# A change to a kernel

A Trainium2 kernel in raw Bass. Each change is traced through the code before it is run; then its result is given, and at the end why.

## The inputs

From the reference program:

~~~python
kernel_name = 'mk_adaln_ffn_d4_seqx_r4_d091f4'
~~~

The reference program's inputs, by name, type and shape:

~~~text
x: float32 [8, 512, 256]
cond_1024: float32 [8, 256]
L0_cond_Wx: float32 [256, 256]
L0_cond_Wh: float32 [256, 256]
L0_ffn_clip_x: float32 [1]
L0_ffn_clip_down: float32 [1]
L0_ffn_w_gate: float32 [704, 256]
L0_ffn_w_up: float32 [704, 256]
L0_ffn_w_down: float32 [256, 704]
L1_cond_W_z: float32 [256, 256]
L1_cond_U_z: float32 [256, 256]
L1_cond_C_z: float32 [256, 256]
L1_cond_b_z: float32 [256]
L1_cond_W_r: float32 [256, 256]
L1_cond_U_r: float32 [256, 256]
L1_cond_C_r: float32 [256, 256]
L1_cond_b_r: float32 [256]
L1_cond_W: float32 [256, 256]
L1_cond_U: float32 [256, 256]
L1_cond_C: float32 [256, 256]
L1_cond_b: float32 [256]
L1_ffn_Wg: float32 [256, 8]
L1_ffn_W1: float32 [8, 256, 512]
L1_ffn_b1: float32 [8, 512]
L1_ffn_W2: float32 [8, 512, 256]
L1_ffn_b2: float32 [8, 256]
L2_cond_Wx: float32 [256, 256]
L2_cond_Wh: float32 [256, 256]
L2_cond_b: float32 [256]
L2_ffn_ln_g: float32 [256]
L2_ffn_ln_b: float32 [256]
L2_ffn_Wr: float32 [256, 7]
L2_ffn_W1: float32 [7, 256, 1024]
L2_ffn_W3: float32 [7, 256, 1024]
L2_ffn_W2: float32 [7, 1024, 256]
L2_ffn_W1s: float32 [256, 1024]
L2_ffn_W3s: float32 [256, 1024]
L2_ffn_W2s: float32 [1024, 256]
L3_cond_Wx: float32 [256, 1024]
L3_cond_Wh: float32 [256, 1024]
L3_cond_b: float32 [1024]
L3_ffn_Wg: float32 [256, 16]
L3_ffn_bg: float32 [16]
L3_ffn_w1: float32 [16, 256, 256]
L3_ffn_b1: float32 [16, 1]
L3_ffn_w2: float32 [16, 256, 256]
L3_ffn_b2: float32 [16, 1]
L3_ffn_w3: float32 [16, 256, 256]
L3_ffn_b3: float32 [16, 1]
~~~

## The kernel

This version passes the check below. Parts that the changes do not touch are left out, as marked.

~~~python
from contextlib import ExitStack
import concourse.bass as bass
from concourse import mybir
F32 = mybir.dt.float32
BF16 = mybir.dt.bfloat16
F16 = mybir.dt.float16
U32 = mybir.dt.uint32
ALU = mybir.AluOpType
ACT = mybir.ActivationFunctionType
AX_X = mybir.AxisListType.X
RMAX = bass.bass_isa.ReduceOp.max
P = 128
B, T, D = 8, 512, 256
N = B * T
KC = D // P
GROUP = 512
GROUPS = N // GROUP
TILES = GROUP // P
NT = N // P
ROUND = 12582912.0
QMAX = 127.0
class Chain:
    def __init__(self, eng, sem, base=0):
        self.eng, self.sem, self.base, self.n = eng, sem, base, 0
    def link(self, ins):
        self.n += 1
        ins.then_inc(self.sem, 1)
        self.eng.wait_ge(self.sem, self.base + self.n)
def carry(eng, passed):
    eng.sem_inc(passed, 1)
def chunks(w):
    return w.rearrange("(k p) n -> p k n", p=P)
# ... lines 33 to 36 left out
PARTS = 2
TOP = 14
def find_scale(nc, ch, w, col, exponent, amax, amax_all):
    nc.vector.tensor_reduce(col[:, 0:1], w, AX_X, ALU.max, apply_absolute_value=True).then_inc(amax, 1)
    ch.eng.wait_ge(amax_all, 1)
# ... lines 42 to 45 left out
    ch.link(nc.vector.reciprocal(col[:, 2:3], col[:, 3:4]))
def all_max(nc, pool, col, amax, amax_all):
    pool.wait_ge(amax, 1)
    nc.gpsimd.partition_all_reduce(col[:, 1:2], col[:, 0:1], P, RMAX).then_inc(amax_all, 1)
def hinted_loop(nc, eng, n):
    return nc.Fori(0, n, engines=bass.OrderedEngineSet([eng.engine]), hint_back_edge=True)
def scale_register(nc, name, value):
    reg = nc.scalar.alloc_register(name)
    nc.scalar.load(reg, value[0:1, :].bitcast(U32))
    return reg
def split_weights(nc, ch, w, scale, parts, done):
    ch.link(nc.vector.tensor_scalar(w, w, scale, None, ALU.mult))
    ch.link(nc.vector.tensor_copy(parts[:, 0], w))
    nc.vector.tensor_tensor(parts[:, 1], w, parts[:, 0], ALU.subtract).then_inc(done, 1)
def recurrent(nc, out, w, cols, state):
    for part in reversed(range(PARTS)):
        for k in reversed(range(KC)):
# ... lines 63 to 69 stand in the diff
    HALF = COLS // 2
    with ExitStack() as ctx:
        def sb(n, s, d=F32):
            return ctx.enter_context(nc.sbuf_tensor(f"{name}_{n}", s, d))
        pre = [[ctx.enter_context(nc.psum_tensor(f"{name}_pre{p}{o}", [P, KC, HALF], F32)) for o in range(2)]
               for p in range(2)]
        ring = sb("ring", [P, 2, KC, COLS])
        wx, wh = sb("wx", [P, KC, D]), sb("wh", [P, KC, D])
        col, exponent = sb("col", [P, 4]), sb("exponent", [P, 1], U32)
        wp = sb("wp", [P, PARTS, KC, D], F16)
        hi, lo = sb("hi", [P, KC, B], F16), sb("lo", [P, KC, B], F16)
        bias_sb = sb("bias", [P, KC])
        (loaded, amax, amax_all, scaled, split, dve_c, pre_ready, hi_ready, lo_ready, h_ready, ring_free) = (
            sem(f"{name}_{n}") for n in ("loaded", "amax", "amax_all", "scaled", "split", "dve_c", "pre_ready",
                                         "hi_ready", "lo_ready", "h_ready", "ring_free"))
        n_loads = 3 + before + (bias is not None)
# ... lines 86 to 91 stand in the diff
            sp.dma_start(wx[:], chunks(Wx)).then_inc(loaded, 16)
            sp.dma_start(wh[:], chunks(Wh)).then_inc(loaded, 16)
# ... lines 94 to 99 stand in the diff
        @block.tensor
        def _(pe):
            def project(p, base, piece):
                o, m, k = piece
                out = pre[p][o][:, m, :]
                first = (m, k) == (0, 0)
                if k < KC:
                    x = xT[:, k, bass.ds(base, COLS)].rearrange("p (s o b) -> p o s b", o=2, b=B)[:, o]
                    nc.tensor.matmul(out, wx[:, k, m * P:(m + 1) * P], x, start=first, stop=False,
                                     skip_group_check=True)
                else:
                    nc.tensor.matmul(out, ident[:], bias_sb[:, m:m + 1].broadcast_to([P, HALF]),
                                     start=first, stop=False, skip_group_check=True)
# ... lines 113 to 133 left out
        def _(act):
# ... lines 135 to 137 left out
            with hinted_loop(nc, act, PAIRS) as i:
                for p in range(2):
                    act.wait_ge(ring_free, i * 2 + (p + 1))
                    for s in range(STEPS):
                        c0, at = s // 2 * B, s * B
                        act.wait_ge(pre_ready, i * (2 * STEPS) + (p * STEPS + s + 1))
                        src = pre[p][s % 2][:, :, c0:c0 + B]
                        nc.scalar.activation(hi[:], src, ACT.Tanh, scale=back).then_inc(hi_ready, 1)
                        nc.scalar.activation(ring[:, p, :, at:at + B], src, ACT.Tanh,
                                             scale=back).then_inc(h_ready, 1)
        @block.vector
        def _(dve):
            dve.wait_ge(loaded, 16 * n_loads)
            ch = Chain(dve, dve_c)
            find_scale(nc, ch, wh.rearrange("p k n -> p (k n)"), col, exponent, amax, amax_all)
            if bias is not None:
# ... lines 154 to 173 stand in the diff
    PAIRS = T // (2 * STEPS)
# ... lines 175 to 180 stand in the diff
        def bank(n):
            return ctx.enter_context(nc.psum_tensor(f"l3_{n}", [P, 4, COLS], F32))
        pre_ifg = [[bank(f"ifg{p}{m}") for m in range(KC)] for p in range(2)]
        pre_o = [[bank(f"o{p}{m}") for m in range(KC)] for p in range(2)]
        ring = sb("ring", [P, 2, KC, COLS])
        wx, wh = sb("wx", [P, KC, 4 * D]), sb("wh", [P, KC, 4 * D])
        wp = sb("wp", [P, PARTS, KC, 4 * D], F16)
        col, exponent = sb("col", [P, 4]), sb("exponent", [P, 1], U32)
# ... lines 189 to 195 stand in the diff
        names = ("loaded", "b_loaded", "amax", "amax_all", "scaled", "split", "dve_c", "dve_b")
        (loaded, b_loaded, amax, amax_all, scaled, split, dve_c, dve_b) = (sem(f"l3_{n}") for n in names)
        names = ("ifg_pre", "o_pre", "if_done", "g_done", "o_done", "tc_done", "fresh_done", "cell_ready",
                 "hi_ready", "h_ready", "lo_ready")
        (ifg_pre, o_pre, if_done, g_done, o_done, tc_done, fresh_done, cell_ready, hi_ready, h_ready,
         lo_ready) = ([sem(f"l3_{n}{m}") for m in range(KC)] for n in names)
        pieces = [(g, m, k) for g in range(4) for m in range(KC) for k in range(KC + 1)]
        block = ctx.enter_context(nc.Block())
        @block.sync
        def _(sp):
            sp.dma_start(brow[:], bias.unsqueeze(0).broadcast_to([THIRD * 3, 4 * D])).then_inc(b_loaded, 16)
            sp.dma_start(wx[:], chunks(Wx)).then_inc(loaded, 16)
            sp.dma_start(wh[:], chunks(Wh)).then_inc(loaded, 16)
            sp.dma_start(ring[:, 1, :, COLS - B:], chunks(h0)).then_inc(loaded, 16)
        @block.tensor
        def _(pe):
            def cols(g, m):
                return slice((GATES[g] * KC + m) * P, (GATES[g] * KC + m + 1) * P)
            def sums(p, g, m):
                return pre_o[p][m][:, 0, :] if g == O_ else pre_ifg[p][m][:, g, :]
            def project(p, base, piece):
                g, m, k = piece
                out = sums(p, g, m)
                first = k == 0 and g in (I_, O_)
                if k < KC:
                    nc.tensor.matmul(out, wx[:, k, cols(g, m)], xT[:, k, bass.ds(base, COLS)],
                                     start=first, stop=False, skip_group_check=True)
                else:
                    nc.tensor.matmul(out, b3[:, cols(g, m)], ones[:], start=first, stop=False,
                                     skip_group_check=True)
            pe.wait_ge(scaled, 1)
            for piece in pieces:
                project(0, 0, piece)
            pe.wait_ge(split, 1)
            for i in range(PAIRS):
                for p in range(2):
                    for s in range(STEPS):
                        at = s * B
                        q = i * (2 * STEPS) + (p * STEPS + s)
# ... lines 235 to 261 stand in the diff
                            for piece in pieces[s * len(pieces) // STEPS:(s + 1) * len(pieces) // STEPS]:
                                project(1 - p, i * (2 * COLS) + (p + 1) * COLS, piece)
        @block.gpsimd
        def _(pool):
            all_max(nc, pool, col, amax, amax_all)
        @block.scalar
        def _(act):
            act.preload_act_table(ACT.Sigmoid)
            act.wait_ge(scaled, 1)
            back = scale_register(nc, "l3_back", col[:, 3:4])
            for i in range(PAIRS):
                for p in range(2):
                    for s in range(STEPS):
                        at = s * B
                        q = i * (2 * STEPS) + (p * STEPS + s)
                        for m in range(KC):
                            act.wait_ge(ifg_pre[m], q + 1)
                            nc.scalar.activation(s_if[m][:], pre_ifg[p][m][:, I_:F_ + 1, at:at + B], ACT.Sigmoid,
                                                 scale=back).then_inc(if_done[m], 1)
                            nc.scalar.activation(s_g[m][:], pre_ifg[p][m][:, G_, at:at + B], ACT.Tanh,
                                                 scale=back).then_inc(g_done[m], 1)
                        for m in range(KC):
                            act.wait_ge(o_pre[m], q + 1)
                            nc.scalar.activation(s_o[m][:], pre_o[p][m][:, 0, at:at + B], ACT.Sigmoid,
                                                 scale=back).then_inc(o_done[m], 1)
                            act.wait_ge(cell_ready[m], q + 2)
                            nc.scalar.activation(tc[m][:], cell[m][:], ACT.Tanh).then_inc(tc_done[m], 1)
        @block.vector
        def _(dve):
            for m in range(KC):
                nc.vector.memset(cell[m][:], 0.0).then_inc(cell_ready[m], 1)
            split_bias(nc, dve, dve_b, b_loaded, brow, b_part, b3, ones)
            dve.wait_ge(loaded, 48)
            ch = Chain(dve, dve_c)
            find_scale(nc, ch, wh.rearrange("p k n -> p (k n)"), col, exponent, amax, amax_all)
# ... lines 297 to 302 stand in the diff
                dve.wait_ge(hi_ready[m], 1)
                nc.vector.tensor_tensor(lo[1][:, m], last, hi[1][:, m], ALU.subtract).then_inc(lo_ready[m], 1)
            for i in range(PAIRS):
                for p in range(2):
                    for s in range(STEPS):
                        q = i * (2 * STEPS) + (p * STEPS + s)
                        j = s % 2
                        for m in range(KC):
                            dve.wait_ge(cell_ready[m], q + 1)
                            dve.wait_ge(if_done[m], q + 1)
                            nc.vector.tensor_tensor(fc[m][:], s_if[m][:, F_], cell[m][:], ALU.mult)
                            dve.wait_ge(g_done[m], q + 1)
                            nc.vector.tensor_tensor(ig[m][:], s_if[m][:, I_], s_g[m][:],
                                                    ALU.mult).then_inc(fresh_done[m], 1)
                            dve.wait_ge(fresh_done[m], q + 1)
                            nc.vector.tensor_tensor(cell[m][:], fc[m][:], ig[m][:],
                                                    ALU.add).then_inc(cell_ready[m], 1)
                        for m in range(KC):
                            this = ring[:, p, m, s * B:(s + 1) * B]
                            dve.wait_ge(o_done[m], q + 1)
                            dve.wait_ge(tc_done[m], q + 1)
# ... lines 324 to 336 stand in the diff
    FULL = F // P
    with ExitStack() as ctx:
        def sb(n, s, d=F32):
            return ctx.enter_context(nc.sbuf_tensor(f"l0f_{n}", s, d))
# ... lines 341 to 369 stand in the diff
            @block.gpsimd
            def _(pool):
                nc.gpsimd.tensor_copy(identb[:], ident[:]).then_inc(idb, 1)
                pool.wait_ge(amax, 1)
# ... lines 374 to 402 stand in the diff
                    nc.vector.tensor_copy(wuT[:, k, 0:F], tps[2 + k][:, 0:F])
                for c in range(FC):
                    nc.vector.tensor_copy(wdT[0:SZ[c], c, :], tps[4 + c // 3][0:SZ[c], (c % 3) * D:(c % 3 + 1) * D])
# ... lines 406 to 412 stand in the diff
                            last = nc.tensor.transpose(tps[2 * j + k][:, c * P:c * P + SZ[c]],
                                                       qb[key][0:SZ[c], c, k * P:(k + 1) * P],
                                                       identb[0:SZ[c], 0:SZ[c]])
                        last.then_inc(turned, 1)
                for c in range(FC):
                    for k in range(KC):
                        last = nc.tensor.transpose(
                            tps[4 + c // 3][0:SZ[c], (c % 3) * D + k * P:(c % 3) * D + (k + 1) * P],
                            qb["d"][:, k, c * P:c * P + SZ[c]], identb[:])
                    if c % 3 == 2 or c == FC - 1:
                        last.then_inc(turned, 1)
        with ExitStack() as inner:
            xq = inner.enter_context(nc.sbuf_tensor("l0u_xq", [P, KC, N], BF16))
            sig = inner.enter_context(nc.sbuf_tensor("l0u_sig", [P, 2, GROUP], F32))
            silu = inner.enter_context(nc.sbuf_tensor("l0u_silu", [P, 2, GROUP], F32))
            gb = [inner.enter_context(nc.psum_tensor(f"l0u_g{j}", [P, GROUP], F32)) for j in range(2)]
            ub = [inner.enter_context(nc.psum_tensor(f"l0u_u{j}", [P, GROUP], F32)) for j in range(2)]
            dve_c, xq_ready, banks_free, gu_ready, sig_ready, silu_done, h_done = (
                sem(f"l0u_{n}") for n in ("dve_c", "xq_ready", "banks_free", "gu_ready", "sig_ready",
# ... lines 432 to 434 left out
            def _(dve):
# ... lines 436 to 443 left out
                for k in range(KC):
# ... lines 445 to 447 left out
                    nc.vector.tensor_scalar(xq[:, k, :], x, -QMAX - 1.0, None, ALU.max).then_inc(xq_ready, 1)
                dve.nop().then_inc(banks_free, 2)
                with dve.Fori(0, GROUPS) as g:
                    for c in range(FC):
# ... lines 452 to 461 left out
                        nc.vector.tensor_reduce(amax_h[:, c, bass.ds(g, 1)], h, AX_X, ALU.max,
                                                apply_absolute_value=True).then_inc(banks_free, 1)
# ... lines 464 to 477 left out
            def _(act):
                act.preload_act_table(ACT.Sigmoid)
                with act.Fori(0, GROUPS) as g:
                    for c in range(FC):
                        j = c % 2
                        act.wait_ge(gu_ready, g * FC + (c + 1))
                        nc.scalar.activation(sig[:, j], gb[j][:], ACT.Sigmoid,
                                             scale=s_g[:, c:c + 1]).then_inc(sig_ready, 1)
        with ExitStack() as inner:
# ... lines 487 to 490 left out
            dve_c, amax, amax_all, minus, clipped, hq_ready, o_ready, dve_d, out_done = (
                sem(f"l0d_{n}") for n in ("dve_c", "amax", "amax_all", "minus", "clipped", "hq_ready", "o_ready",
# ... lines 493 to 495 left out
            def _(act):
                act.wait_ge(minus, 1)
                with act.Fori(0, GROUPS // 2) as g2:
                    for j in range(2):
                        act.wait_ge(clipped, g2 * 2 + (j + 1))
                        h = hbuf[:, :, bass.ds((g2 * 2 + j) * GROUP, GROUP)]
                        nc.scalar.activation(hq[:, j], h, ACT.Identity, bias=down_by[:, 0:1]).then_inc(hq_ready, 1)
            @block.gpsimd
            def _(pool):
                pool.wait_ge(amax, 1)
                nc.gpsimd.partition_all_reduce(scratch[:, 5:6], scratch[:, 4:5], P, RMAX).then_inc(amax_all, 1)
            @block.vector
            def _(dve):
                nc.vector.memset(down_by[:], -ROUND).then_inc(minus, 1)
                ch = Chain(dve, dve_c)
                nc.vector.tensor_reduce(scratch[:, 4:5], amax_h[:], mybir.AxisListType.XY, ALU.max).then_inc(amax, 1)
                dve.wait_ge(amax_all, 1)
# ... lines 513 to 550 left out
        last = nc.vector.max(top[:, t, :], scores[:, t, :])
# ... lines 552 to 554 left out
        last = nc.vector.max_index(idx[:, t, :], top[:, t, :], scores[:, t, :])
# ... lines 556 to 561 left out
def layer1(nc, sem, xT, ident, condT, W, U, C, bias, Wg, experts, gathers):
    STEPS = 16
    COLS = STEPS * B
# ... lines 565 to 567 left out
    CT = CHUNK // P
# ... lines 569 to 572 left out
    PAIRS = 2 * CT
    NTILE = PAIRS + E - 1
    ROWS = NTILE * P
    THIRD = 32
    WIDE = 4 * B
# ... lines 578 to 606 left out
        for g, shift in ((slot - 2, POS), (slot - 1, 0)):
# ... lines 608 to 622 left out
    with ExitStack() as ctx:
        def sb(n, s, d=F32):
            return ctx.enter_context(nc.sbuf_tensor(f"l1_{n}", s, d))
        def ps(n, s):
            return ctx.enter_context(nc.psum_tensor(f"l1_ps_{n}", s, F32))
# ... lines 628 to 631 left out
        ring = sb("ring", [P, 2, KC, COLS])
# ... lines 633 to 640 left out
        rh, kept, fresh = (sb(n, [P, KC, B]) for n in ("rh", "kept", "fresh"))
        hi_w, lo_w, rh_hi_w, rh_lo_w = (sb(n, [P, KC, WIDE], F16) for n in ("hi", "lo", "rh_hi", "rh_lo"))
        hi, lo, rh_hi, rh_lo = (t[:, :, 0:B] for t in (hi_w, lo_w, rh_hi_w, rh_lo_w))
# ... lines 644 to 651 left out
        tot, run, before, off = (sb(n, [P, E, PAIRS]) for n in ("tot", "run", "before", "off"))
# ... lines 653 to 659 left out
        rows = [sb(f"rows{j}", [P, D]) for j in range(2)]
# ... lines 661 to 667 left out
        (loaded, amax, amax_all, scaled, split, dve_c, v_zero, v_cond, v_pre, v_ready, r_pre, z_pre, hh_pre, r_done,
         zc_done, hh_done, rh_hi_ready, rh_done, rh_lo_ready, fresh_done, hi_ready, h_ready,
         lo_ready) = (sem(f"l1_{n}") for n in names)
# ... lines 671 to 674 left out
        (f_loaded, consts, zero_ready, zeroed, c_ready, scores_pre, exp_in, expd, dve_d, masked, rank_pre, placed,
         tile_known, turn_pre, send_ready, turned, rowsT_ready, h_pre, hid_ready, y_pre, y_done, gated,
         back_pre, rank_read, x_ready, passed, passed_d) = (sem(f"l1_{n}") for n in names)
        rows_in, stored = ([sem(f"l1_{n}{j}") for j in range(2)] for n in ("rows_in", "stored"))
# ... lines 679 to 681 left out
        def sums(g, p):
            return pre_z[p] if g == 1 else pre_rh[p][:, g // 2]
        @block.sync
        def _(sp):
            sp.dma_start(cond_sb[:], chunks(condT)).then_inc(loaded, 16)
            for g in range(NG):
                sp.dma_start(u[:, g], chunks(U[g])).then_inc(loaded, 16)
                sp.dma_start(w[:, g], chunks(W[g])).then_inc(loaded, 16)
                sp.dma_start(c_w[:, g], chunks(C[g])).then_inc(loaded, 16)
                sp.dma_start(bias_row[:, g], bias[g].unsqueeze(0).broadcast_to([3 * THIRD, D])).then_inc(loaded, 16)
            sp.dma_start(wg[:], chunks(Wg)).then_inc(f_loaded, 16)
# ... lines 693 to 696 left out
            def load(g, n):
                m = g * NTILE + n
                if m >= 2:
                    sp.wait_ge(turned, m - 1)
# ... lines 701 to 718 left out
        def _(pool):
# ... lines 720 to 732 left out
            def weights(m):
# ... lines 734 to 781 left out
        def _(pe):
            def project(p, base, piece):
                g, m, k = piece
                out = sums(g, p)[:, m, :]
                first = (m, k) == (0, 0) and g < 2
# ... lines 787 to 792 left out
            def recur(g, p, at, state):
                n = min(WIDE, COLS - at)
                for m in range(KC):
                    last = recurrent(nc, sums(g, p)[:, m, at:at + n], up[g], slice(m * P, (m + 1) * P),
                                     state[:, :, 0:n])
                return last
# ... lines 799 to 897 left out
            for slot in range(NCH + 2):
                for s in range(SLOT):
                    q = slot * SLOT + s
                    p, at = q // STEPS % 2, q % STEPS * B
# ... lines 902 to 921 left out
        def _(act):
            def relu(g, n, c):
# ... lines 924 to 927 left out
                nc.scalar.activation(hid[:, m % 2, c, :], h_ps[c % 2][:, 0:P], ACT.Relu,
                                     bias=wbuf[m % 3][:, AT_B1 + c:AT_B1 + c + 1]).then_inc(hid_ready, 1)
# ... lines 930 to 950 left out
            for slot in range(NCH + 2):
                for s in range(SLOT):
                    q = slot * SLOT + s
                    p, at = q // STEPS % 2, q % STEPS * B
                    if q < T:
                        act.wait_ge(r_pre, q + 1)
                        nc.scalar.activation(r[:], sums(0, p)[:, :, at:at + B], ACT.Sigmoid,
                                             scale=forth).then_inc(r_done, 1)
                        act.wait_ge(z_pre, q + 1)
                        nc.scalar.activation(z[:], sums(1, p)[:, :, at:at + B], ACT.Sigmoid, scale=forth)
                        nc.scalar.activation(zc[:], sums(1, p)[:, :, at:at + B], ACT.Sigmoid,
                                             scale=minus).then_inc(zc_done, 1)
                    ffn(slot, 2 * s)
                    if q < T:
                        act.wait_ge(hh_pre, q + 1)
                        nc.scalar.activation(hh[:], sums(2, p)[:, :, at:at + B], ACT.Tanh,
                                             scale=forth).then_inc(hh_done, 1)
                    ffn(slot, 2 * s + 1)
        @block.vector
        def _(dve):
# ... lines 971 to 1076 left out
            nc.vector.tensor_reduce(col[:, 0:1], u.rearrange("p g k n -> p (g k n)"), AX_X, ALU.max,
                                    apply_absolute_value=True).then_inc(amax, 1)
# ... lines 1079 to 1084 left out
            for j in range(3):
                at = slice(j * THIRD, j * THIRD + B)
# ... lines 1087 to 1096 left out
            scale = col[0:3 * THIRD, 2:3]
# ... lines 1098 to 1102 left out
            for j in range(3):
                ch.link(nc.vector.tensor_copy(v_part[j][:], vrow[:]))
                at = slice(j * THIRD, j * THIRD + B)
# ... lines 1106 to 1148 left out
def layer2_scan(nc, sem, xT, cT, ident, hN, scores, Wx, Wh, bias, h0, Wr, ln_g, ln_b,
                shared_w, FC):
    STEPS = 32
    COLS = STEPS * B
    NCH = T // STEPS
    CT = COLS // P
# ... lines 1155 to 1174 left out
    with ExitStack() as ctx:
        def sb(n, s, d=F32):
            return ctx.enter_context(nc.sbuf_tensor(f"l2_{n}", s, d))
        def ps(n, s):
            return ctx.enter_context(nc.psum_tensor(f"l2_ps_{n}", s, F32))
        pre = [[ps(f"pre{p}{o}", [P, KC, HALF]) for o in range(2)] for p in range(2)]
        ring = sb("ring", [P, 2, KC, COLS])
        wx, wh = sb("wx", [P, KC, D]), sb("wh", [P, KC, D])
        col, exponent = sb("col", [P, 4]), sb("exponent", [P, 1], U32)
        wp = sb("wp", [P, PARTS, KC, D], F16)
        hi, lo = sb("hi", [P, KC, B], F16), sb("lo", [P, KC, B], F16)
        bias_sb = sb("bias", [P, KC])
        stage, rows, hT = sb("stage", [P, KC, COLS]), sb("rows", [P, CT, D]), sb("hT", [P, KC, COLS])
# ... lines 1188 to 1422 left out
def l2_ffn(nc, sem, xT, cT, ident, hN, scores, shared_w, first_f, out, a):
    W1, W3, W2 = a["L2_ffn_W1"], a["L2_ffn_W3"], a["L2_ffn_W2"]
    E, _, F = W1.shape
    FC = F // P
    E8 = 8
    CAP = -(-5 * (4 * 512) * 2 // (4 * E))
    ROWS = E * CAP
    RT = 6
    RP = CAP // RT
    HALF = CAP // 2
    WIDE = 512
# ... lines 1434 to 1440 left out
    with ExitStack() as ctx:
        def sb(n, s, d=F32):
            return ctx.enter_context(nc.sbuf_tensor(f"l2f_{n}", s, d))
# ... lines 1444 to 1454 left out
        with ExitStack() as inner:
            def sb(n, s, d=F32):
                return inner.enter_context(nc.sbuf_tensor(f"l2r_{n}", s, d))
            def ps(n, s):
                return inner.enter_context(nc.psum_tensor(f"l2r_ps_{n}", s, F32))
            JE = 2 * E8
            iota_e, first = sb("iota_e", [P, E8]), sb("first", [P, E8])
# ... lines 1462 to 1468 left out
            tot, run, before, off = (sb(n, [P, JE, NT]) for n in ("tot", "run", "before", "off"))
# ... lines 1470 to 1642 left out
        with ExitStack() as inner:
            def sb(n, s, d=F32):
                return inner.enter_context(nc.sbuf_tensor(f"l2e_{n}", s, d))
            def ps(n, s):
                return inner.enter_context(nc.psum_tensor(f"l2e_ps_{n}", s, F32))
            rows, rowsT = sb("rows", [RP, 2, RT, D]), sb("rowsT", [P, 2, KC, CAP])
# ... lines 1649 to 1751 left out
        with ExitStack() as inner:
            def sb(n, s, d=F32):
                return inner.enter_context(nc.sbuf_tensor(f"l2c_{n}", s, d))
            def ps(n, s):
                return inner.enter_context(nc.psum_tensor(f"l2c_ps_{n}", s, F32))
# ... lines 1757 to 1843 left out
def l3_ffn(nc, sem, cT, ident, out, a):
# ... lines 1845 to 1848 left out
    PAIRS = B // 2
# ... lines 1850 to 1852 left out
    with ExitStack() as ctx:
        def sb(n, s, d=F32):
            return ctx.enter_context(nc.sbuf_tensor(f"l3f_{n}", s, d))
# ... lines 1856 to 1859 left out
        def load(sp, e):
            for tile, w in ((w1, w1d), (w2, w2d), (w3, w3d)):
                sp.dma_start(tile[:, e % 3], chunks(w[e])).then_inc(s_w[e % 3], 16)
        with ExitStack() as inner:
            def sb(n, s, d=F32):
                return inner.enter_context(nc.sbuf_tensor(f"l3r_{n}", s, d))
            def ps(n, s):
                return inner.enter_context(nc.psum_tensor(f"l3r_ps_{n}", s, F32))
            wg, wg_pad, bg_sb = sb("wg", [P, KC, E]), sb("wg_pad", [P, KC, B, B, E]), sb("bg", [P, 1])
            rows = sb("rows", [P, 2, TILES, D])
# ... lines 1870 to 1879 left out
            (loaded, zero, consts, padded, turned, copied, scores_pre, dve_c, exp_in, expd, found,
             tv_pre) = (sem(f"l3r_{n}") for n in names)
            rows_out = [sem(f"l3r_rows_out{p}") for p in range(2)]
            block = inner.enter_context(nc.Block())
            @block.sync
            def _(sp):
                sp.dma_start(wg[:], chunks(Wg)).then_inc(loaded, 16)
# ... lines 1887 to 1906 left out
            def _(pe):
                def turn(g):
                    for t in range(TILES):
# ... lines 1910 to 1914 left out
                        if t % 2 == 1:
                            last.then_inc(turned, 1)
# ... lines 1917 to 1929 left out
                nc.tensor.transpose(v_ps[:], vals.rearrange("p c k -> p (c k)"), ident[:]).then_inc(tv_pre, 1)
            @block.scalar
            def _(act):
                act.preload_act_table(ACT.Exp)
                for g in range(GROUPS):
# ... lines 1935 to 1940 left out
                    for h in range(2):
                        act.wait_ge(turned, g * 2 + h + 1)
# ... lines 1943 to 1978 left out
        with ExitStack() as inner:
            def sb(n, s, d=F32):
                return inner.enter_context(nc.sbuf_tensor(f"l3e_{n}", s, d))
            def ps(n, s):
                return inner.enter_context(nc.psum_tensor(f"l3e_ps_{n}", s, F32))
# ... lines 1984 to 1990 left out
            (turned, gotT_ready, h1_pre, h1_ready, h2_pre, h2_ready, y_pre, res_ready,
             passed) = (sem(f"l3e_{n}") for n in names)
            s_got = [sem(f"l3e_got{p}") for p in range(3)]
            added = [sem(f"l3e_added{p}") for p in range(2)]
# ... lines 1995 to 1997 left out
            def _(sp):
                for e in range(3, E):
                    sp.wait_ge(y_pre, (e - 2) * PAIRS)
                    load(sp, e)
            @block.gpsimd
            def _(pool):
                def gather(e):
                    if e >= 3:
                        pool.wait_ge(turned, e - 2)
                    for q in range(PAIRS):
                        nc.gpsimd.indirect_dma_start(
                            out=got[:, e % 3, q, :], out_offset=None, in_=c_rows,
                            in_offset=bass.IndirectOffsetOnAxis(ap=place[:, e, q:q + 1], axis=0),
                            bounds_check=N - 1, oob_is_err=False).then_inc(s_got[e % 3], 16)
                def scatter(e):
                    pool.wait_ge(res_ready, e * PAIRS + PAIRS)
# ... lines 2014 to 2031 left out
            def _(pe):
                def turn(e):
# ... lines 2034 to 2038 left out
                    last.then_inc(turned, 1)
# ... lines 2040 to 2080 left out
            def _(dve):
                def take(e):
                    dve.wait_ge(turned, e + 1)
# ... lines 2084 to 2086 left out
                def finish(e):
                    if e >= 2:
                        dve.wait_ge(added[e % 2], e // 2 * MOVED)
                    for q in range(PAIRS):
                        dve.wait_ge(y_pre, e * PAIRS + (q + 1))
# ... lines 2092 to 2101 left out
def constants(nc, sem, ident, xT, xT_dram, pad):
    ready, loaded = sem("ident_ready"), sem("x_loaded")
    with nc.Block() as block:
        @block.gpsimd
        def _(pool):
            nc.gpsimd.memset(ident[:], 0.0).then_inc(ready, 1)
            nc.gpsimd.memset(xT[:, :, N:N + pad], 0.0).then_inc(ready, 1)
# ... lines 2109 to 2113 left out
        def _(sp):
            sp.dma_start(xT[:, :, 0:N], chunks(xT_dram)).then_inc(loaded, 16)
            sp.wait_ge(loaded, 16)
def run_stage(nc, stage, *args):
    with ExitStack() as ctx:
        used = []
        def sem(name):
            used.append(ctx.enter_context(nc.semaphore(name)))
            return used[-1]
        stage(nc, sem, *args)
        with nc.Block() as block:
            @block.sync
            def _(sp):
                for s in used:
                    sp.sem_clear(s)
def split_bias(nc, dve, done, b_loaded, brow, b_part, b3, ones):
    third = b3.shape[0] // 3
    ch = Chain(dve, done)
# ... lines 2132 to 2134 left out
    for j in range(3):
        ch.link(nc.vector.tensor_copy(b_part[j][:], brow[:]))
        rows = slice(j * third, j * third + 1)
        last = nc.vector.tensor_copy(b3[rows], b_part[j][rows])
        if j < 2:
            last = nc.vector.tensor_tensor(brow[:], brow[:], b_part[j][:], ALU.subtract)
        ch.link(last)
def program(nc, a, out):
    PAD = 32 * B
    with ExitStack() as ctx:
        ident = ctx.enter_context(nc.sbuf_tensor("ident", [P, P], F32))
        xT = ctx.enter_context(nc.sbuf_tensor("x_T", [P, KC, N + PAD], F32))
# ... lines 2147 to 2155 stand in the diff
                  [a["L1_cond_C_r"], a["L1_cond_C_z"], a["L1_cond_C"]],
                  [a["L1_cond_b_r"], a["L1_cond_b_z"], a["L1_cond_b"]],
                  a["L1_ffn_Wg"], a["L1_ffn_experts"], gathers)
        with ExitStack() as inner:
            hN = inner.enter_context(nc.sbuf_tensor("h_rows", [P, NT, D], F32))
            scores = inner.enter_context(nc.sbuf_tensor("scores", [P, NT, 8], F32))
            F = a["L2_ffn_W1s"].shape[1]
            shared_w = [(inner.enter_context(nc.sbuf_tensor(f"shared_{n}", shape, F32)), a[f"L2_ffn_W{n}s"])
                        for n, shape in (("1", [P, KC, F]), ("3", [P, KC, F]), ("2", [P, F // P, D]))]
            run_stage(nc, layer2_scan, xT, cT, ident, hN, scores, a["L2_cond_Wx"], a["L2_cond_Wh"],
                      a["L2_cond_b"], a["condT"], a["L2_ffn_Wr"], a["L2_ffn_ln_g"], a["L2_ffn_ln_b"], shared_w,
                      7)
            run_stage(nc, l2_ffn, xT, cT, ident, hN, scores, shared_w, 7, out, a)
        run_stage(nc, lstm_scan, xT, cT, ident, a["L3_cond_Wx"], a["L3_cond_Wh"], a["L3_cond_b"], a["condT"])
        run_stage(nc, l3_ffn, cT, ident, out, a)
# ... lines 2171 to 2186 left out
        np.repeat(b2, P, axis=0)], axis=1)
# ... lines 2188 to 2196 left out
~~~

## The check

Each version is built for the chip and then run in the instruction-level simulator with its race detector on. The run must end, and the outputs must be finite and agree with the reference within bounds. A version can fail by a data race, a semaphore race, a deadlock, NaN or inf, wrong values, a read of memory that it has not written, or a refusal by the build. The simulator fills memory that was never written with NaN and refuses most reads of bytes that still belong to an earlier tile.

## Change 1, to the kernel above

~~~diff
--- before.py
+++ after.py
@@ -63,7 +63,7 @@
             last = nc.tensor.matmul(out, w[:, part, k, cols], state[:, k], start=False, stop=True,
                                     skip_group_check=True)
     return last
-def tanh_scan(nc, sem, name, xT, cT, ident, Wx, Wh, bias, h0, before):
+def tanh_scan(nc, sem, name, xT, cT, ident, Wx, Wh, bias, h0, before, weights, quantized, scales, peaks):
     STEPS = 32
     COLS = STEPS * B
     PAIRS = T // (2 * STEPS)
@@ -86,6 +86,14 @@
         parts = KC + (bias is not None)
         pieces = [(o, m, k) for o in range(2) for m in range(KC) for k in range(parts)]
         shift = B if before else 0
+        F = weights["g"].shape[0]
+        FC, FULL, LAST = -(-F // P), F // P, F - (-(-F // P) - 1) * P
+        rows = {"g": sb("rows_g", [P, FC, D]), "u": sb("rows_u", [P, FC, D]), "d": sb("rows_d", [P, KC, F])}
+        inv = sb("inv", [P, 1])
+        q_loaded, q_done = sem(f"{name}_q_loaded"), sem(f"{name}_q_done")
+        ROW_TILES = [(key, c, LAST if c == FC - 1 else P) for key in "gu" for c in range(FC)]
+        ROW_TILES += [("d", c, P) for c in range(KC)]
+        PARTS_OF_ROW = 6
         block = ctx.enter_context(nc.Block())
         @block.sync
         def _(sp):
@@ -94,6 +102,11 @@
             sp.dma_start(ring[:, 1, :, COLS - B:], chunks(h0)).then_inc(loaded, 16)
             if before:
                 sp.dma_start(cT[:, :, 0:B], chunks(h0)).then_inc(loaded, 16)
+            for key in "gu":
+                sp.dma_start(rows[key][:, 0:FULL, :], weights[key][0:FULL * P, :].rearrange("(c p) n -> p c n", p=P)
+                             ).then_inc(q_loaded, 16)
+                sp.dma_start(rows[key][0:LAST, FC - 1, :], weights[key][(FC - 1) * P:F, :]).then_inc(q_loaded, 16)
+            sp.dma_start(rows["d"][:], chunks(weights["d"])).then_inc(q_loaded, 16)
             if bias is not None:
                 with nc.allow_non_contiguous_dma(reason="256 bias values"):
                     sp.dma_start(bias_sb[:], bias.rearrange("(k p) -> p k", p=P)).then_inc(loaded, 16)
@@ -154,20 +167,50 @@
                 ch.link(nc.vector.tensor_scalar(bias_sb[:], bias_sb[:], col[:, 2:3], None, ALU.mult))
             nc.vector.tensor_scalar(wx[:], wx[:], col[:, 2:3], None, ALU.mult).then_inc(scaled, 1)
             split_weights(nc, ch, wh[:], col[:, 2:3], wp, split)
+            def quantize(n):
+                key, c, used = ROW_TILES[n // PARTS_OF_ROW]
+                w, scale = rows[key][0:used, c, :], scales[key][0:used, c:c + 1]
+                dve.wait_ge(q_loaded, 16 * 5)
+                if n:
+                    dve.wait_ge(q_done, n)
+                part = n % PARTS_OF_ROW
+                if part == 0:
+                    nc.vector.tensor_reduce(scale, w, AX_X, ALU.max, apply_absolute_value=True).then_inc(q_done, 1)
+                if part == 1:
+                    nc.vector.tensor_scalar(scale, scale, 1.0 / QMAX, None, ALU.mult).then_inc(q_done, 1)
+                if part == 2:
+                    nc.vector.reciprocal(inv[0:used], scale).then_inc(q_done, 1)
+                if part == 3:
+                    nc.vector.tensor_scalar(w, w, inv[0:used], ROUND, ALU.mult, ALU.add).then_inc(q_done, 1)
+                if part == 4:
+                    nc.vector.tensor_scalar(w, w, -ROUND, QMAX, ALU.add, ALU.min).then_inc(q_done, 1)
+                if part == 5:
+                    nc.vector.tensor_scalar(quantized[key][0:used, c, :], w, -QMAX - 1.0, None,
+                                            ALU.max).then_inc(q_done, 1)
+            def peak(chunk, cols):
+                return nc.vector.tensor_reduce(peaks[:, chunk:chunk + 1], ring[:, chunk % 2, :, cols],
+                                               mybir.AxisListType.XY, ALU.max, apply_absolute_value=True)
             last = ring[:, 1, :, COLS - B:]
+            peak(2 * PAIRS + 1, slice(COLS - B, COLS))
             nc.vector.tensor_copy(hi[:], last).then_inc(hi_ready, 1)
             dve.wait_ge(hi_ready, 1)
             nc.vector.tensor_tensor(lo[:], last, hi[:], ALU.subtract).then_inc(lo_ready, 1)
             dve.nop().then_inc(ring_free, 2)
-            with hinted_loop(nc, dve, PAIRS) as i:
-                for p in range(2):
-                    for s in range(STEPS):
-                        at = s * B
-                        dve.wait_ge(h_ready, i * (2 * STEPS) + (p * STEPS + s + 1))
-                        nc.vector.tensor_tensor(lo[:], ring[:, p, :, at:at + B], hi[:],
-                                                ALU.subtract).then_inc(lo_ready, 1)
-                    nc.vector.tensor_copy(cT[:, :, bass.ds(i * (2 * COLS) + (p * COLS + shift), COLS)],
-                                          ring[:, p, :, :]).then_inc(ring_free, 1)
+            for chunk in range(2 * PAIRS):
+                p = chunk % 2
+                for s in range(STEPS):
+                    at = s * B
+                    q = chunk * STEPS + s
+                    dve.wait_ge(h_ready, q + 1)
+                    nc.vector.tensor_tensor(lo[:], ring[:, p, :, at:at + B], hi[:], ALU.subtract).then_inc(lo_ready, 1)
+                    if s == 1 and chunk:
+                        peak(chunk - 1, slice(0, COLS)).then_inc(ring_free, 1)
+                    elif s >= 4 and chunk and s < STEPS - 1:
+                        n = (chunk - 1) * (STEPS - 5) + s - 4
+                        if n < len(ROW_TILES) * PARTS_OF_ROW:
+                            quantize(n)
+                nc.vector.tensor_copy(cT[:, :, chunk * COLS + shift:(chunk + 1) * COLS + shift], ring[:, p, :, :])
+            peak(2 * PAIRS - 1, slice(0, COLS - shift if shift else COLS))
 def lstm_scan(nc, sem, xT, cT, ident, Wx, Wh, bias, h0):
     STEPS = 16
     COLS = STEPS * B
@@ -175,6 +218,7 @@
     I_, F_, G_, O_ = range(4)
     GATES = (0, 1, 3, 2)
     THIRD = 32
+    WIDE = 4 * B
     with ExitStack() as ctx:
         def sb(n, s, d=F32):
             return ctx.enter_context(nc.sbuf_tensor(f"l3_{n}", s, d))
@@ -189,7 +233,8 @@
         brow = sb("brow", [THIRD * 3, 4 * D])
         b_part = [sb(f"b_part{j}", [THIRD * 3, 4 * D], BF16) for j in range(3)]
         b3, ones = sb("b3", [THIRD * 3, 4 * D], BF16), sb("ones", [THIRD * 3, COLS], BF16)
-        hi, lo = ([sb(f"{n}{j}", [P, KC, B], F16) for j in range(2)] for n in ("hi", "lo"))
+        hi_w, lo_w = ([sb(f"{n}{j}", [P, KC, WIDE], F16) for j in range(2)] for n in ("hi", "lo"))
+        hi, lo = ([t[:, :, 0:B] for t in wide] for wide in (hi_w, lo_w))
         s_if = [sb(f"s_if{m}", [P, 2, B]) for m in range(KC)]
         s_g, s_o, cell, fc, ig, tc = ([sb(f"{n}{m}", [P, B]) for m in range(KC)]
                                       for n in ("s_g", "s_o", "cell", "fc", "ig", "tc"))
@@ -235,27 +280,28 @@
                         j = (s + 1) % 2
                         def recur(m, k, state, gates):
                             for g in gates:
+                                bank = (pre_o if g == O_ else pre_ifg)[p][m].rearrange("p g n -> p (g n)")
+                                first = (0 if g == O_ else g) * COLS + at
                                 for part in reversed(range(PARTS)):
-                                    last = nc.tensor.matmul(sums(p, g, m)[:, at:at + B], wp[:, part, k, cols(g, m)],
+                                    last = nc.tensor.matmul(bank[:, first:first + WIDE], wp[:, part, k, cols(g, m)],
                                                             state[j][:, k], start=False, stop=True,
                                                             skip_group_check=True)
                             return last
                         pe.wait_ge(hi_ready[0], q + 1)
-                        recur(0, 0, hi, (I_, F_, G_))
-                        recur(1, 0, hi, (I_, F_, G_))
+                        recur(0, 0, hi_w, (I_, F_, G_))
+                        recur(1, 0, hi_w, (I_, F_, G_))
+                        pe.wait_ge(hi_ready[1], q + 1)
+                        recur(0, 1, hi_w, (I_, F_, G_))
                         pe.wait_ge(lo_ready[0], q + 1)
-                        recur(0, 0, lo, (I_, F_, G_))
-                        pe.wait_ge(hi_ready[1], q + 1)
-                        recur(0, 1, hi, (I_, F_, G_))
-                        recur(1, 0, lo, (I_, F_))
+                        recur(0, 0, lo_w, (I_, F_, G_))
                         pe.wait_ge(lo_ready[1], q + 1)
-                        recur(0, 1, lo, (I_, F_, G_)).then_inc(ifg_pre[0], 1)
-                        recur(1, 0, lo, (G_,))
-                        recur(1, 1, hi, (I_, F_, G_))
-                        recur(1, 1, lo, (I_, F_, G_)).then_inc(ifg_pre[1], 1)
+                        recur(0, 1, lo_w, (I_, F_, G_)).then_inc(ifg_pre[0], 1)
+                        recur(1, 1, hi_w, (I_, F_, G_))
+                        recur(1, 0, lo_w, (I_, F_, G_))
+                        recur(1, 1, lo_w, (I_, F_, G_)).then_inc(ifg_pre[1], 1)
                         for m in range(KC):
                             for k in range(KC):
-                                for state in (hi, lo):
+                                for state in (hi_w, lo_w):
                                     last = recur(m, k, state, (O_,))
                             last.then_inc(o_pre[m], 1)
                         if i * 2 + p + 1 < 2 * PAIRS:
@@ -297,6 +343,8 @@
             ch.link(nc.vector.tensor_scalar(b3[:], b3[:], col[0:THIRD * 3, 2:3], None, ALU.mult))
             nc.vector.tensor_scalar(wx[:], wx[:], col[:, 2:3], None, ALU.mult).then_inc(scaled, 1)
             split_weights(nc, ch, wh[:], col[:, 2:3], wp, split)
+            for t in (*hi_w, *lo_w):
+                ch.link(nc.vector.memset(t[:], 0.0))
             for m in range(KC):
                 last = ring[:, 1, m, COLS - B:]
                 nc.vector.tensor_copy(hi[1][:, m], last).then_inc(hi_ready[m], 1)
@@ -324,13 +372,14 @@
                             nc.vector.tensor_tensor(hi[j][:, m], s_o[m][:], tc[m][:], ALU.mult
                                                     ).then_inc(hi_ready[m], 1)
                             nc.vector.tensor_tensor(this, s_o[m][:], tc[m][:], ALU.mult).then_inc(h_ready[m], 1)
+                        for m in range(KC):
+                            this = ring[:, p, m, s * B:(s + 1) * B]
                             dve.wait_ge(hi_ready[m], q + 2)
                             dve.wait_ge(h_ready[m], q + 1)
                             nc.vector.tensor_tensor(lo[j][:, m], this, hi[j][:, m], ALU.subtract
                                                     ).then_inc(lo_ready[m], 1)
                     nc.vector.tensor_copy(cT[:, :, bass.ds(i * (2 * COLS) + p * COLS, COLS)], ring[:, p, :, :])
-def l0_ffn(nc, sem, xT, cT, ident, clip_x, clip_down, w_gate, w_up, w_down):
-    F = w_gate.shape[0]
+def l0_ffn(nc, sem, xT, cT, ident, clip_x, clip_down, F, qb, scales, peaks):
     FC = -(-F // P)
     SZ = [min(P, F - c * P) for c in range(FC)]
     LAST = SZ[-1]
@@ -341,29 +390,20 @@
         hbuf = sb("hbuf", [P, FC, N])
         wgT, wuT = sb("wgT", [P, KC, FC * P], BF16), sb("wuT", [P, KC, FC * P], BF16)
         wdT = sb("wdT", [P, FC, D], BF16)
-        s_g, s_u, s_d = sb("s_g", [P, FC]), sb("s_u", [P, FC]), sb("s_d", [P, KC])
+        s_g, s_u, s_d = (scales[key] for key in "gud")
         clips, sig2 = sb("clips", [P, 2]), sb("sig2", [P, 2])
         amax_h = sb("amax_h", [P, FC, GROUPS])
         scratch = sb("scratch", [P, 16])
         with ExitStack() as inner:
             def sb(n, s, d=F32):
                 return inner.enter_context(nc.sbuf_tensor(f"l0q_{n}", s, d))
-            rows = {"g": sb("rows_g", [P, FC, D]), "u": sb("rows_u", [P, FC, D]), "d": sb("rows_d", [P, KC, F])}
-            qb = {"g": sb("q_g", [P, FC, D], BF16), "u": sb("q_u", [P, FC, D], BF16), "d": sb("q_d", [P, KC, F], BF16)}
             identb = sb("identb", [P, P], BF16)
-            inv = sb("inv", [P, 2 * FC + KC])
             tps = [inner.enter_context(nc.psum_tensor(f"l0q_t{j}", [P, 1024], BF16)) for j in range(6)]
-            loaded, idb, quant, turned, amax, amax_all, sigs, dve_c = (
-                sem(f"l0q_{n}") for n in ("loaded", "idb", "quant", "turned", "amax", "amax_all", "sigs",
-                                          "dve_c"))
+            loaded, idb, turned, amax, amax_all, sigs = (
+                sem(f"l0q_{n}") for n in ("loaded", "idb", "turned", "amax", "amax_all", "sigs"))
             block = inner.enter_context(nc.Block())
             @block.sync
             def _(sp):
-                for w, t in ((w_gate, rows["g"]), (w_up, rows["u"])):
-                    sp.dma_start(t[:, 0:FULL, :], w[0:FULL * P, :].rearrange("(c p) n -> p c n", p=P)
-                                 ).then_inc(loaded, 16)
-                    sp.dma_start(t[0:LAST, FULL, :], w[FULL * P:F, :]).then_inc(loaded, 16)
-                sp.dma_start(rows["d"][:], chunks(w_down)).then_inc(loaded, 16)
                 with nc.allow_non_contiguous_dma(reason="one value to every partition"):
                     sp.dma_start(clips[:, 0:1], clip_x.unsqueeze(0).broadcast_to([P, 1])).then_inc(loaded, 16)
                     sp.dma_start(clips[:, 1:2], clip_down.unsqueeze(0).broadcast_to([P, 1])).then_inc(loaded, 16)
@@ -374,29 +414,14 @@
                 nc.gpsimd.partition_all_reduce(scratch[:, 1:2], scratch[:, 0:1], P, RMAX).then_inc(amax_all, 1)
             @block.scalar
             def _(act):
-                act.wait_ge(loaded, 16 * 7)
+                act.wait_ge(loaded, 16 * 2)
                 nc.scalar.activation(sig2[:], clips[:], ACT.Sigmoid).then_inc(sigs, 1)
             @block.vector
             def _(dve):
-                ch = Chain(dve, dve_c)
-                nc.vector.tensor_reduce(scratch[:, 0:1], cT[:, :, 0:N], mybir.AxisListType.XY, ALU.max,
-                                        apply_absolute_value=True).then_inc(amax, 1)
+                nc.vector.tensor_reduce(scratch[:, 0:1], peaks[:], AX_X, ALU.max).then_inc(amax, 1)
                 for t in (wgT[:, :, F:], wuT[:, :, F:], wdT[LAST:P, FC - 1, :], s_g[LAST:P, FC - 1:FC],
                           s_u[LAST:P, FC - 1:FC]):
                     nc.vector.memset(t, 0.0)
-                dve.wait_ge(loaded, 16 * 7)
-                jobs = []
-                for key, scale, off in (("g", s_g, 0), ("u", s_u, FC)):
-                    jobs += [(key, c, SZ[c], scale[:, c:c + 1], off + c) for c in range(FC)]
-                jobs += [("d", k, P, s_d[:, k:k + 1], 2 * FC + k) for k in range(KC)]
-                for key, c, n, scale, j in jobs:
-                    w = rows[key][0:n, c, :]
-                    ch.link(nc.vector.tensor_reduce(scale[0:n], w, AX_X, ALU.max, apply_absolute_value=True))
-                    ch.link(nc.vector.tensor_scalar(scale[0:n], scale[0:n], 1.0 / QMAX, None, ALU.mult))
-                    ch.link(nc.vector.reciprocal(inv[0:n, j:j + 1], scale[0:n]))
-                    ch.link(nc.vector.tensor_scalar(w, w, inv[0:n, j:j + 1], ROUND, ALU.mult, ALU.add))
-                    ch.link(nc.vector.tensor_scalar(w, w, -ROUND, QMAX, ALU.add, ALU.min))
-                    nc.vector.tensor_scalar(qb[key][0:n, c, :], w, -QMAX - 1.0, None, ALU.max).then_inc(quant, 1)
                 dve.wait_ge(turned, 6)
                 for k in range(KC):
                     nc.vector.tensor_copy(wgT[:, k, 0:F], tps[k][:, 0:F])
@@ -406,7 +431,6 @@
             @block.tensor
             def _(pe):
                 pe.wait_ge(idb, 1)
-                pe.wait_ge(quant, 2 * FC + KC)
                 for j, key in enumerate("gu"):
                     for k in range(KC):
                         for c in range(FC):
@@ -2147,9 +2171,20 @@
         cT = ctx.enter_context(nc.sbuf_tensor("c_T", [P, KC, N + B], F32))
         gathers = [ctx.enter_context(nc.semaphore(f"l1_{n}")) for n in ("sent", "got_in", "w_in0", "w_in1", "w_in2")]
         run_stage(nc, constants, ident, xT, a["xT"], PAD)
-        run_stage(nc, tanh_scan, "l0", xT, cT, ident, a["L0_cond_WxT"], a["L0_cond_WhT"], None, a["condT"], True)
-        run_stage(nc, l0_ffn, xT, cT, ident, a["L0_ffn_clip_x"], a["L0_ffn_clip_down"], a["L0_ffn_w_gate"],
-               a["L0_ffn_w_up"], a["L0_ffn_w_down"])
+        F0 = a["L0_ffn_w_gate"].shape[0]
+        FC0 = -(-F0 // P)
+        with ExitStack() as inner:
+            def kept(n, shape, d=F32):
+                return inner.enter_context(nc.sbuf_tensor(f"l0f_{n}", shape, d))
+            quantized = {"g": kept("q_g", [P, FC0, D], BF16), "u": kept("q_u", [P, FC0, D], BF16),
+                         "d": kept("q_d", [P, KC, F0], BF16)}
+            scales = {"g": kept("s_g", [P, FC0]), "u": kept("s_u", [P, FC0]), "d": kept("s_d", [P, KC])}
+            peaks = kept("peaks", [P, T // 32 + 2])
+            weights = {"g": a["L0_ffn_w_gate"], "u": a["L0_ffn_w_up"], "d": a["L0_ffn_w_down"]}
+            run_stage(nc, tanh_scan, "l0", xT, cT, ident, a["L0_cond_WxT"], a["L0_cond_WhT"], None, a["condT"], True,
+                      weights, quantized, scales, peaks)
+            run_stage(nc, l0_ffn, xT, cT, ident, a["L0_ffn_clip_x"], a["L0_ffn_clip_down"], F0, quantized, scales,
+                      peaks)
         run_stage(nc, layer1, xT, ident, a["condT"],
                   [a["L1_cond_W_r"], a["L1_cond_W_z"], a["L1_cond_W"]],
                   [a["L1_cond_U_r"], a["L1_cond_U_z"], a["L1_cond_U"]],
~~~

### Trace

1. Hunks in order.
 - `tanh_scan` gains `weights, quantized, scales, peaks`; new SBUF `rows_g/u/d` and `inv`, semaphores `q_loaded`, `q_done`, the list `ROW_TILES` and the number `PARTS_OF_ROW`.
 - SP gets five more DMAs into `rows`, on `q_loaded`.
 - Vector gets `quantize(n)` and `peak(chunk, cols)`; its hinted loop becomes a Python loop over 16 chunks, and `ring_free` moves from the copy to `peak`.
 - `lstm_scan` gets `WIDE`, `hi_w`, `lo_w`, wide recurrent matmuls in `pre_ifg`/`pre_o`, a new PE order, memsets, and a later `lo` subtraction.
 - `l0_ffn` takes `F, qb, scales, peaks`; weight loads, quantizing, `quant` and `dve_c` go; the maximum over `cT` becomes one over `peaks[:]`.
 - `program` allocates `quantized`, `scales`, `peaks` as `l0f_*` tensors around both stages.

2. `q_loaded`: keys g and u give two DMAs each, d gives one, so five times 16 = 80. `dve.wait_ge(q_loaded, 16 * 5)` asks for the full sum of all five, so no partial count can satisfy it. The DMAs do not touch `loaded`, so `n_loads` stays right. `rows[:, 0:FULL]` and `rows[0:LAST, FC - 1]` are disjoint if F is not a multiple of 128. The removed loads wrote column `FULL` of a tile with FC columns, which needs FC-1 = FULL. Disjoint.

3. Does `quantize` cover every row tile? `turned` reaches 6, as two each for g and u plus two for d, so FC is 4 to 6. At FC = 6 there are 6+6+2 = 14 tiles, 84 parts. Chunk 1 with s = 4..30 gives n = 0..26, chunk 2 starts at 27, and chunk 4 ends past 83. The step `STEPS - 5` = 27 matches the count. Part n waits `q_done >= n`, and each part adds one, so each reads its predecessor's completed result: scale, divided scale, `inv`, then w twice, then BF16 output. `inv` is rewritten only after the preceding tile's part 5. All indices are visited once.

4. `ring_free`: it starts at 2. ACT asks for c+1 in chunk c. Chunks 0 and 1 go on 2. Chunk 2 needs 3, supplied at chunk 1, s = 1 by `peak(0)`. A middle case, chunk 8, needs 9: 2 plus the peaks in chunks 1..7 gives 9. Chunk 15 needs 16: 2 plus 14. No cycle, since DVE reaches s = 1 of chunk 1 on ACT work that needs only 2. The `cT` copy of chunk c-1 stands earlier in the DVE queue than the peak that increments, and the Trainium skill (PSUM page, engine queues) calls that queue strict FIFO. Completion is a stronger matter. Between the copy and the peak stand two `lo` subtractions that wait on `h_ready`, and the peak reads the same ring half as the copy. The printed cell update relies on the same form: `fc` has no increment and `ig` carries `fresh_done`. No fault follows from it here.

5. Is the moved `peak` reading the right data? `peak(chunk-1)` reads `ring[:, (chunk-1) % 2]` while ACT writes half `chunk % 2`. The first call, `peak(2 * PAIRS + 1, ...)`, uses half 17 % 2 = 1, columns COLS-B to COLS, which holds h0 loaded by DMA after `loaded`. ACT may write half 1 only in chunk 1, after `lo_ready` and h steps that follow this call. The final peak has `shift` = 8 and reads columns 0..247, which matches `cT[:, :, 0:N]` (h0 plus all but the last eight columns). The values are right where they are taken.

6. Which columns of `peaks` get written? `PAIRS = T // (2 * STEPS)` = 512/64 = 8. The width is `kept("peaks", [P, T // 32 + 2])` = 16+2 = 18, columns 0..17. Writes:
 - initial: 2*8+1 = 17;
 - loop, chunk 1..15: columns 0..14;
 - end: 2*8-1 = 15.
Column 16 is in none of them. The parity requirement (h0 lies in half 1) forced the first index odd and skipped 16.

7. Does anything else write column 16? `peaks` is a new name, so an unchanged line cannot use it; the diff writes it only in `peak`. The memsets in `l0_ffn` cover `wgT`, `wuT`, `wdT`, `s_g`, `s_u` and `down_by`. The read is `nc.vector.tensor_reduce(scratch[:, 0:1], peaks[:], AX_X, ALU.max)`, with all 18 columns. The tensor is placed after `cT` and only the `constants` stage has run before, on `ident` and `xT`. So 4 bytes per partition are read that nobody has written.

8. Space, as the `quantized` tensors now live through the `l0u` part. With FC = 6: ident 512, xT 2*4352*4 = 34816, cT 2*4104*4 = 32832, hbuf 98304, wgT and wuT 6144, wdT 3072, quantized at most 9216, small tensors about 400, xq 16384, sig and silu 8192. The sum is about 209872 bytes. The limit is 224 KiB less 16 KiB, about 208 KiB. It fits by about 3 KB. The `l0d` allocations are left out; they cannot be summed.

9. `lstm_scan` wide matmuls: COLS = 128, at up to 120. Gate G starts at 2*128+120 = 376 and ends at 408 of 512; O ends at 152. Both stay inside one bank. The three extra groups of eight columns come from zeroed parts: `for t in (*hi_w, *lo_w)` memsets all four tiles, chained, before the first `hi` copy and `hi_ready`. Adding zero to future columns is harmless; the spill of I at s = 15 lands in F's used steps 0..2. Columns without a set bit are overwritten with zero in groups that nothing reads.

10. Can the wide PE writes collide with an ACT read? At step q+1 PE first waits `hi_ready[0] >= q+2`, which follows `tc_done[0]`; ACT issues that after both `ifg` reads. The O writes wait through `lo_ready[1]`, behind `o_done[1]`. The moved `lo` subtraction waits for hi and h of its own m, and PE now takes `hi_ready[1]` before `lo_ready[0]`, both in DVE's order. No conflict and no cycle.

11. Removed waits in `l0_ffn`: `loaded` has two DMAs left and waits 16 * 2; `quant` went with its wait, as the quantized rows come from a completed earlier stage. Names `l0f_s_g` etc. are dropped from the `sb` of `l0_ffn` that makes `l0f_` tensors, so none clash.

12. Weighing: the spilled matmuls and the ring hand-over close. The unwritten column 16 of `peaks` is read on every schedule, at the first vector instruction of `l0_ffn`, before any later stage. The likely report is a read of unwritten memory.

Verdict before the run: it reads memory that it has not written, or goes out of bounds (chance of passing: 4 in 100).

### Result

The version read memory that it had not written, or went out of bounds.

~~~text
RuntimeError: Attempt to read data for sbuf tensor l0f_peaks (id: 15) accessed memory that's partially uninitialized
~~~

## Trying a fix

Step 6 already found this fault, and step 7 the read that meets it. The partially uninitialized `l0f_peaks` is `peaks`, 18 columns with 16 unwritten. A repair must separate the result column from the chunk number that selects h0's ring half; the 17 results then fill 17 columns.

~~~diff
--- before.py
+++ after.py
@@ -189,5 +189,6 @@
                                             ALU.max).then_inc(q_done, 1)
             def peak(chunk, cols):
-                return nc.vector.tensor_reduce(peaks[:, chunk:chunk + 1], ring[:, chunk % 2, :, cols],
+                slot = min(chunk, 2 * PAIRS)
+                return nc.vector.tensor_reduce(peaks[:, slot:slot + 1], ring[:, chunk % 2, :, cols],
                                                mybir.AxisListType.XY, ALU.max, apply_absolute_value=True)
             last = ring[:, 1, :, COLS - B:]
@@ -2180,5 +2181,5 @@
                          "d": kept("q_d", [P, KC, F0], BF16)}
             scales = {"g": kept("s_g", [P, FC0]), "u": kept("s_u", [P, FC0]), "d": kept("s_d", [P, KC])}
-            peaks = kept("peaks", [P, T // 32 + 2])
+            peaks = kept("peaks", [P, T // 32 + 1])
             weights = {"g": a["L0_ffn_w_gate"], "u": a["L0_ffn_w_up"], "d": a["L0_ffn_w_down"]}
             run_stage(nc, tanh_scan, "l0", xT, cT, ident, a["L0_cond_WxT"], a["L0_cond_WhT"], None, a["condT"], True,
~~~

The initial call still reads ring half 1 but writes slot 16; the loop writes 0 to 14 and the last call 15. The width is now 17, so the whole-tensor reduction reads only written columns. No instruction or semaphore count changes, and the tensor shrinks by one column. The remaining risk is a later fault that the early stop hid, in the wide matmuls of `lstm_scan`; the waits traced for them appear sufficient. Chance of passing: 88 in 100.

The patched version passed the check.

The run confirms that giving h0's result slot 16 while chunk 17 still selects ring half 1, in a tensor of 17 columns, removes the unwritten read. The patch cures the fault and gives up nothing of the change. The separation was not the only possible repair: a zero written to column 16 before the reduction would also do, since every peak is a maximum of absolute values. The `ring_free` hand-over and the wide matmuls passed only together with it, so neither is proven alone, and the patched version was not run on a chip.

## Why change 1 failed

The rule, that every byte this reduction reads must have been written, comes from the message and the stated check. Before the change the maximum was taken over `cT[:, :, 0:N]`, which the h0 DMA and the chunk copies fill without a gap. On a chip (not run) nothing in the code clears column 16, so leftover bytes would join the maximum that `partition_all_reduce` spreads. A leftover above the true peak would give a wrong maximum; a smaller one would pass unnoticed.

The trace in hindsight. Step 6 decided it, by listing the written columns against the width; step 7 excluded another writer. Both hold. Step 3 inferred FC as 4 to 6 from the wait on `turned`. Step 8 could not sum the left-out `l0d` tensors. Step 4 left the completion of the chunk copy before `ring_free` open. The patched version passed with that order, the wide matmuls and the same buffers except a `peaks` one column narrower, so the simulator accepts them; for the chip that settles nothing.

To carry over. When one whole-buffer reduction is replaced by partial results in a new small tensor, list every index written and compare it with the range the reader takes, above all where one index also selects a buffer half by parity.
